# A change to a kernel

A Trainium2 kernel in raw Bass. Each change is traced through the code before it is run; then its result is given, and at the end why.

## The inputs

The reference program's inputs, by name, type and shape:

~~~text
x: float32 [2, 192, 64, 64]
L0_conv_w_qkv: float32 [576, 192]
L0_conv_b_qkv: float32 [576]
L0_conv_w_dw: float32 [576, 1, 3, 3]
L0_conv_b_dw: float32 [576]
L0_conv_w_proj: float32 [192, 192]
L0_conv_b_proj: float32 [192]
L0_conv_temperature: float32 [4, 1, 1]
L1_conv_ln_w: float32 [192]
L1_conv_ln_b: float32 [192]
L1_conv_Wq: float32 [192, 192]
L1_conv_Wk: float32 [192, 192]
L1_conv_Wv: float32 [192, 192]
L1_conv_w1: float32 [1]
L1_conv_w2: float32 [1]
~~~

## The kernel

This version passes the check below. Parts that the changes do not touch are left out, as marked.

~~~python
from contextlib import ExitStack
import concourse.bass as bass
from concourse import mybir
F32 = mybir.dt.float32
F16 = mybir.dt.float16
F32R = mybir.dt.float32r
ALU = mybir.AluOpType
ACT = mybir.ActivationFunctionType
AX_X = mybir.AxisListType.X
B, C, HH, WW = 2, 192, 64, 64
N = HH * WW
HEADS, HD = 4, 48
CT, CP = 2, 96
P = 128
HALF = 64
KR = HALF + HD
CH = 512
NCH = N // CH
KT = N // P
NB = 1024
NBL = N // NB
ROWS = CH // WW
TAPS = 9
PW = WW + 2
SPLIT = 256.0
ROOT = 16.0
SAFE = 60.0
REST = P - 2 * HD
TAIL = HD - REST
MOVES = 16 * (4 + 4 + 2 + 4)
TILES_PAIR = 3
PR = 4
PAIRS = B * HEADS // 2
# ... lines 34 to 43 stand in the diff
            return ctx.enter_context(nc.sbuf_tensor(name, shape, dt))
        def sem(name):
            return ctx.enter_context(nc.semaphore(name))
        NT = B * CT
        xin = sb("gn_x", [CP, NT, N])
        group = sb("gn_group", [CP, CP])
        stats = sb("gn_stats", [CP, NT, NCH, 6])
        mv = sb("gn_mv", [CP, NT, 2])
        mean = sb("gn_mean", [CP, NT])
        dev = sb("gn_dev", [CP, NT])
        var = sb("gn_var", [CP, NT])
        half = sb("gn_half", [CP, NT])
        y = sb("gn_y", [CP, NT])
        t = sb("gn_t", [CP, NT])
        ps = ctx.enter_context(nc.psum_tensor("gn_ps", [P, 2, CH], F32))
        x_in = [sem(f"gn_x_in{i}") for i in range(NT)]
# ... lines 60 to 67 left out
        with nc.Block() as block:
            @block.sync
            def _(sp):
                for i in range(NT):
                    sp.dma_start(xin[:, i, :], x[i // CT, (i % CT) * CP:(i % CT + 1) * CP, :]).then_inc(x_in[i], 16)
                    if i == 0:
                        sp.dma_start(group[:, :], consts["group"]).then_inc(group_in, 16)
                for i in range(NT):
                    sp.wait_ge(z_made, i + 1)
                    sp.dma_start(z_dram[i // CT, (i % CT) * CP:(i % CT + 1) * CP, :], xin[:, i, :]).then_inc(z_out, 16)
# ... lines 78 to 85 left out
            def _(pe):
                pe.wait_ge(group_in, 16)
                for k, src in enumerate((mean, var)):
                    pe.wait_ge(asked, k + 1)
                    pe.matmul(ps[0:CP, k, 0:NT], group[:, :], src[:, :], start=True, stop=True).then_inc(summed, 1)
            @block.vector
            def _(dve):
# ... lines 93 to 103 left out
                dve.tensor_copy(mean[:, :], mv[:, :, 0]).then_inc(asked, 1)
                dve.wait_ge(summed, 1)
                dve.wait_ge(asked, 1)
                link(dve.tensor_tensor(dev[:, :], mean[:, :], ps[0:CP, 0, 0:NT], ALU.subtract))
                link(dve.tensor_copy(mean[:, :], ps[0:CP, 0, 0:NT]))
                link(dve.tensor_tensor(dev[:, :], dev[:, :], dev[:, :], ALU.mult))
                dve.tensor_tensor(var[:, :], mv[:, :, 1], dev[:, :], ALU.add).then_inc(asked, 1)
                dve.wait_ge(summed, 2)
                dve.wait_ge(asked, 2)
                dve.tensor_scalar(var[:, :], ps[0:CP, 1, 0:NT], 1e-5, None, ALU.add).then_inc(pow_asked, 1)
                dve.wait_ge(powed, 2)
                dve.wait_ge(pow_asked, 1)
                link(dve.scalar_tensor_tensor(out=t[:, :], in0=var[:, :], scalar=-0.5, in1=y[:, :], op0=ALU.mult, op1=ALU.mult))
                link(dve.tensor_tensor(t[:, :], t[:, :], y[:, :], ALU.mult))
                link(dve.scalar_tensor_tensor(out=y[:, :], in0=t[:, :], scalar=1.5, in1=y[:, :], op0=ALU.add, op1=ALU.mult))
                for i in range(NT):
                    dve.tensor_scalar(xin[:, i, :], xin[:, i, :], mean[:, i:i + 1], y[:, i:i + 1],
                                      ALU.subtract, ALU.mult).then_inc(z_made, 1)
class Uses:
    def __init__(self, base):
        self.base, self.n = base, 0
# ... lines 125 to 131 stand in the diff
        def psum(name, shape):
            return ctx.enter_context(nc.psum_tensor(name, shape, F32))
        def sem(name):
            return ctx.enter_context(nc.semaphore(name))
        ZS = 4
        z = sb("z", [CP, ZS, CT, CH])
        w = sb("w", [CP, TILES_PAIR, CT, P])
        vec = sb("vec", [P, TILES_PAIR, TAPS + 2])
        pad = sb("pad", [KR, PW, PW])
        qk = sb("qk", [KR, N])
        vv = sb("vv", [KR, N])
        sq = sb("sq", [KR, N])
        ss = sb("ss", [P, 2, CH])
        nrm = sb("nrm", [P, 2, KT])
        nry = sb("nry", [P, 2, KT])
        nrt = sb("nrt", [P, 2, KT])
        mhalf = sb("mhalf", [P, 2, KT])
        u = sb("u", [KR, NB])
        hi = sb("hi", [KR, 2, NB], F16)
        lo = sb("lo", [KR, 2, NB], F16)
        q_a = sb("q_a", [P, 2, N], F16)
        k_a = sb("k_a", [P, 2, N], F16)
        q_b = sb("q_b", [P, 2, N // 2], F16)
        k_b = sb("k_b", [P, 2, N], F16)
        vt = sb("vt", [P, 2, KT, HALF])
        prob = sb("prob", [P, PR, NB])
        acc_s = sb("acc_s", [P, CH])
        rden = sb("rden", [P, CH])
# ... lines 160 to 166 stand in the diff
        root = sb("root", [P, B * HEADS])
        alpha = sb("alpha", [P, B * HEADS, 2])
        cura = sb("cura", [P, 2])
        cur = sb("cur", [P, 2])
        ps_s = psum("ps_s", [P, 2, NB])
        ps_a = psum("ps_a", [P, 2, CH])
        ps_h = psum("ps_h", [P, 2, CH])
        z_in = [sem(f"z_in{i}") for i in range(ZS)]
        w_in = [sem(f"w_in{i}") for i in range(TILES_PAIR)]
        const_in = sem("const_in")
        help_full = sem("help_full")
        help_free = sem("help_free")
        conv_op = sem("conv_op")
        sq_done = sem("sq_done")
        ss_out = sem("ss_out")
        ss_in = sem("ss_in")
        norm_asked = sem("norm_asked")
        powed = sem("powed")
        norm_op = sem("norm_op")
        rn_out = sem("rn_out")
        rn_in = sem("rn_in")
        unit_op = sem("unit_op")
        lo_done = sem("lo_done")
        split_in = [sem(f"split_in{i}") for i in range(2)]
        cur_set = sem("cur_set")
        scores = sem("scores")
# ... lines 193 to 198 stand in the diff
        zero_set = sem("zero_set")
        vt_set = sem("vt_set")
        vstep = sem("vstep")
# ... lines 202 to 214 stand in the diff
                                 w_qkv[tile]).then_inc(w_in[slot], 16)
                    for h in range(2):
                        sp.dma_start(vec[h * HALF:h * HALF + HD, slot, :], vecs[tile, h]).then_inc(w_in[slot], 16)
                def load_z(chunks, tile, batch, taken):
                    for c in chunks:
                        if taken is not None:
                            sp.wait_ge(help_full, taken + c % ZS)
# ... lines 222 to 227 stand in the diff
                        sp.dma_start(o_dram[g, :, j * NB + h * CH:j * NB + (h + 1) * CH],
                                     o_s[h * HALF:h * HALF + HD, j % 2, :]).then_inc(o_out, 16)
                    sp.wait_ge(o_out, 32 * (NBL * g + j + 1))
                    sp.sem_inc(o_stored, 1)
                def sums_out(free_needed, k):
                    sp.wait_ge(help_free, free_needed)
                    for q in range(2):
                        for h in range(2):
                            sp.dma_start(ss_dram[h:h + 1, q * N // 2:(q + 1) * N // 2].rearrange("o (c n) -> (o c) n", c=4),
                                         ss[h * (SUM_M - 1)::SUM_M, q, :]).then_inc(ss_out, 16)
                    sp.wait_ge(ss_out, 64 * k + 64)
                    sp.dma_start(nrm[:, :, :], ss_dram.rearrange("h (p t) -> p h t", p=P)).then_inc(ss_in, 16)
                def norms_out(k):
                    sp.wait_ge(norm_op, 5 * k + 5)
                    sp.dma_start(rn_dram.rearrange("h (p t) -> p h t", p=P), nry[:, :, :]).then_inc(rn_out, 16)
                    sp.wait_ge(rn_out, 16 * k + 16)
                    for h in range(2):
                        sp.dma_start(sq[h * HALF:h * HALF + HD, :],
                                     rn_dram[h:h + 1, :].partition_broadcast(HD)).then_inc(rn_in, 16)
                def split_out(slot, k, scores_needed):
                    if scores_needed is not None:
                        sp.wait_ge(scores, scores_needed)
                    for c in range(4):
                        cols = slice(c * NB, (c + 1) * NB)
                        half = slice(c * CH, (c + 1) * CH)
                        sp.wait_ge(unit_op, 8 * k + 2 * c + 2)
                        for dst, src in ((q_a[0:HD], hi[0:HD]), (q_a[HD:2 * HD], hi[0:HD]), (k_a[0:HD], hi[HALF:KR]),
                                         (k_a[2 * HD:P], hi[HALF:HALF + REST])):
                            sp.dma_start(dst[:, slot, cols], src[:, c % 2, :]).then_inc(split_in[c % 2], 16)
                        for r in range(4):
                            sp.dma_start(k_b[r * REST:r * REST + TAIL, slot, cols], hi[HALF + REST:KR, c % 2, :]).then_inc(split_in[c % 2], 16)
                        sp.wait_ge(lo_done, 4 * k + c + 1)
                        for dst, src in ((k_a[HD:2 * HD], lo[HALF:KR]), (q_a[2 * HD:P], lo[0:REST])):
                            sp.dma_start(dst[:, slot, cols], src[:, c % 2, :]).then_inc(split_in[c % 2], 16)
                        for r in range(4):
                            sp.dma_start(q_b[r * REST:r * REST + TAIL, slot, half], lo[REST:HD, c % 2, (r % 2) * CH:(r % 2 + 1) * CH]
                                         ).then_inc(split_in[c % 2], 16)
                sp.sem_inc(o_stored, 2)
                sp.wait_ge(zero_set, 1)
                for t in range(TILES_PAIR):
                    load_w(t, t)
                load_z(range(4), 0, 0, None)
                load_z(range(4, 8), 0, 0, 1)
                load_z(range(4), 1, 0, 5)
                sums_out(10, 0)
                load_z(range(4, 8), 1, 0, 11)
                norms_out(0)
                load_z(range(4), 2, 0, 15)
                split_out(0, 0, None)
                def pair(i, last):
                    base, g = USE_FIRST + i * USE_PAIR, 2 * i
                    if not last:
                        sp.wait_ge(conv_op, CONV_OPS * (3 * i + 2))
                        for t in range(2):
                            load_w(t, 3 * i + 3 + t)
                    load_z(range(4, 8), 3 * i + 2, i // 2, base + 1)
# ... lines 284 to 295 stand in the diff
                        sp.wait_ge(conv_op, CONV_OPS * (3 * i + 3))
# ... lines 297 to 312 stand in the diff
                pair(PAIRS - 1, True)
            @block.gpsimd
            def _(pool):
                pool.memset(w[:, :, :, :], 0.0)
# ... lines 317 to 322 stand in the diff
                pool.memset(vt[:, :, :, HD:HD + 1], 1.0).then_inc(vt_set, 1)
                def prepare(k, convs):
                    pool.wait_ge(conv_op, CONV_OPS * convs)
                    for c in range(4):
                        cols = slice(c * NB, (c + 1) * NB)
                        pool.tensor_tensor(sq[:, cols], qk[:, cols], qk[:, cols], ALU.mult).then_inc(sq_done, 1)
                    pool.wait_ge(norm_asked, k + 1)
                    pool.tensor_tensor(nry[:, :, :], nrm[:, :, :], mhalf[:, :, :], ALU.pow).then_inc(powed, 1)
                    for c in range(4):
                        pool.wait_ge(unit_op, 8 * k + 2 * c + 2)
                        pool.tensor_tensor(lo[:, c % 2, :], u[:, :], hi[:, c % 2, :], ALU.subtract).then_inc(lo_done, 1)
                pool.wait_ge(zero_set, 3)
                pool.wait_ge(root_asked, 1)
                pool.tensor_tensor(root[:, :], root[:, :], half_t[:, :], ALU.pow).then_inc(rooted, 1)
                prepare(0, 1)
                def pair(i, last):
# ... lines 339 to 361 left out
            def _(pe):
                def project(slot, tile, c, use):
                    n, bank = use
                    helper_free(n)
                    pe.wait_ge(z_in[c % ZS], 16 * (2 * tile + c // ZS + 1))
                    for t in range(CT):
                        ins = pe.matmul(ps_h[0:KR, bank, :], w[:, slot, t, 0:KR], z[:, c % ZS, t, :],
                                        start=(t == 0), stop=(t == CT - 1))
                    ins.then_inc(help_full, 1)
                def helper_free(n):
                    if not isinstance(n, int) or n >= 2:
                        pe.wait_ge(help_free, n - 1)
                def sums(q, k, use):
                    n, bank = use
                    helper_free(n)
                    pe.wait_ge(sq_done, 4 * k + 2 * q + 2)
                    for c in range(4):
                        ins = pe.matmul(ps_h[c * SUM_M:(c + 1) * SUM_M, bank, :], ones_blk[0:KR, HALF - SUM_M + 1:HALF + 1],
                                        sq[:, (4 * q + c) * CH:(4 * q + c + 1) * CH], start=True, stop=True)
                    ins.then_inc(help_full, 1)
                def transpose_v(q, use):
                    n, bank = use
                    helper_free(n)
                    for m4 in range(4):
# ... lines 386 to 396 stand in the diff
                for c in range(8):
                    project(0, 0, c, uses.next())
                for q in range(2):
                    sums(q, 0, uses.next())
                pe.wait_ge(w_in[1], 48)
                for c in range(8):
                    project(1, 1, c, uses.next())
                pe.wait_ge(conv_op, CONV_OPS * 2)
                for q in range(8):
                    transpose_v(q, uses.next())
                def score(slot, g, a):
                    if a == 0:
                        for c in range(2):
                            pe.wait_ge(split_in[c], MOVES * 2 * (g + 1))
                    for n in (a, a + 1):
                        j, m = n // KT, n % KT
                        pe.wait_ge(exped, STEPS * g + n + 1)
                        for h in range(2):
                            cols = slice(j * NB + h * CH, j * NB + (h + 1) * CH)
# ... lines 416 to 422 left out
                                      q_b[r:r + TAIL, slot, j * CH:(j + 1) * CH], start=False, stop=True).then_inc(scores, 1)
                def head(slot, g, base, prep, last=False):
                    uses = Uses(base)
                    def weigh(a):
                        j, m = a // KT, a % KT
                        pe.wait_ge(exped, STEPS * g + a + 3)
                        if m == 0:
                            pe.wait_ge(acc_free, NBL * g + j + 1)
                        for h in range(2):
                            ins = pe.matmul(ps_a[h * HALF:(h + 1) * HALF, j % 2, :], vt[:, slot, m, :],
                                            prob[:, a % PR, h * CH:(h + 1) * CH], start=(m == 0), stop=(m == KT - 1))
                        ins.then_inc(pv_done, 1)
                    for a in range(0, STEPS, 2):
                        if a + 2 < STEPS:
                            score(slot, g, a + 2)
# ... lines 438 to 452 stand in the diff
                            if m == 3:
                                pe.wait_ge(w_in[2], 48 * (i + 1))
                            project(2, 3 * i + 2, (m - 3) // 2, uses.next())
                        if j == 1 and m in (18, 22):
                            sums((m - 18) // 4, 2 * i + 1, uses.next())
                        if j == 3 and m in range(16, 32, 2):
                            transpose_v((m - 16) // 2, uses.next())
                    head(0, 2 * i, USE_FIRST + i * USE_PAIR, prep)
                def odd(i, last):
                    def prep(j, m, uses):
                        if last:
                            return
                        if j == 0 and m in range(3, 19, 2):
                            if m == 3:
                                pe.wait_ge(w_in[0], 48 * (i + 2))
                            project(0, 3 * i + 3, (m - 3) // 2, uses.next())
                        if j == 1 and m in (18, 20):
                            sums((m - 18) // 2, 2 * i + 2, uses.next())
                        if j == 1 and m in range(22, 30):
                            if m == 22:
                                pe.wait_ge(w_in[1], 48 * (i + 2))
                            project(1, 3 * i + 4, m - 22, uses.next())
                        if j == 3 and m in range(16, 32, 2):
                            if m == 16:
                                pe.wait_ge(conv_op, CONV_OPS * (3 * i + 5))
                            transpose_v((m - 16) // 2, uses.next())
                    head(1, 2 * i + 1, USE_FIRST + i * USE_PAIR + USE_EVEN, prep, last)
                pe.wait_ge(help_free, USE_FIRST)
# ... lines 481 to 487 left out
            def _(dve):
                def full(n):
                    dve.wait_ge(help_full, n + 1)
                def evac_project(slot, c, use):
                    n, bank = use
                    full(n)
                    rows = slice(1 + c * ROWS, 1 + (c + 1) * ROWS)
                    dve.tensor_scalar(pad[:, rows, 1:WW + 1], ps_h[0:KR, bank, :].rearrange("p (r c) -> p r c", c=WW),
                                      vec[0:KR, slot, 0:1], None, ALU.add).then_inc(help_free, 1)
                def conv(slot, dst, tiles, n_free, first=0, end=CONV_OPS):
                    dve.wait_ge(help_free, n_free)
                    for op in range(first, end):
# ... lines 500 to 503 left out
                        out = dst[:, h * N // 2:(h + 1) * N // 2].rearrange("p (r c) -> p r c", c=WW)
# ... lines 505 to 512 left out
                def evac_sums(q, use):
                    n, bank = use
                    full(n)
                    dve.tensor_copy(ss[:, q, :], ps_h[:, bank, :]).then_inc(help_free, 1)
# ... lines 517 to 521 left out
                def norms(k):
                    dve.wait_ge(norm_asked, k + 1)
                    dve.wait_ge(powed, k + 1)
                    dve.tensor_copy(cura[:, :], alpha[:, bass.ds(k, 1), :].rearrange("p o h -> p (o h)"))
# ... lines 526 to 535 left out
                def split(k, chunks=range(4)):
                    dve.wait_ge(rn_in, 32 * k + 32)
                    for c in chunks:
                        cols = slice(c * NB, (c + 1) * NB)
# ... lines 540 to 543 left out
                        for h in range(2):
                            r = slice(h * HALF, h * HALF + HD)
                            ins = dve.tensor_tensor(u[r, :], qk[r, cols], sq[r, cols], ALU.mult)
                        ins.then_inc(unit_op, 1)
                        dve.wait_ge(unit_op, 8 * k + 2 * c + 1)
                        if c >= 2 or not (isinstance(k, int) and k == 0):
                            dve.wait_ge(split_in[c % 2], MOVES * (2 * k + c // 2))
                        dve.tensor_copy(hi[:, c % 2, :], u[:, :]).then_inc(unit_op, 1)
                def evac_vt(slot, q, use):
                    n, bank = use
                    full(n)
                    dve.tensor_copy(vt[:, slot, q * 4:(q + 1) * 4, 0:HD],
                                    ps_h[:, bank, :].rearrange("p (m d) -> p m d", d=P)[:, :, slot * HALF:slot * HALF + HD]
                                    ).then_inc(help_free, 1)
                def set_cur(slot, g):
                    dve.wait_ge(vstep, 4)
                    if not (isinstance(g, int) and g == 0):
                        dve.wait_ge(exped, STEPS * (g - 1) + 3)
                    dve.tensor_copy(cur[:, slot:slot + 1], tabs[:, bass.ds(g, 1)]).then_inc(cur_set, 1)
                def copy_acc(g, j):
# ... lines 564 to 575 stand in the diff
                dve.wait_ge(const_in, 16 * NCONST)
                dve.tensor_scalar(tabs[:, :], temp[:, :], -1.0, None, ALU.mult).then_inc(vstep, 1)
                dve.wait_ge(vstep, 1)
                dve.tensor_tensor(tabs[:, :], tabs[:, :], temp[:, :], ALU.max).then_inc(vstep, 1)
                dve.wait_ge(vstep, 2)
                dve.tensor_scalar(root[:, :], tabs[:, :], 1e-30, None, ALU.max).then_inc(root_asked, 1)
                dve.tensor_scalar(tabs[:, :], tabs[:, :], -1.0, SAFE, ALU.mult, ALU.add).then_inc(vstep, 1)
                dve.wait_ge(vstep, 3)
                dve.tensor_scalar(tabs[:, :], tabs[:, :], 0.0, None, ALU.min).then_inc(vstep, 1)
                set_cur(0, 0)
                dve.memset(u[:, :], 0.0).then_inc(vstep, 1)
                dve.wait_ge(vstep, 5)
                dve.wait_ge(rooted, 1)
                dve.tensor_scalar(alpha[:, :, 1], root[:, :], ROOT, None, ALU.mult)
                dve.reciprocal(root[:, :], root[:, :]).then_inc(vstep, 1)
                dve.wait_ge(vstep, 6)
# ... lines 592 to 597 left out
                for c in range(8):
                    evac_project(0, c, uses.next())
                conv(0, qk, 0, 8)
                for q in range(2):
                    evac_sums(q, uses.next())
                dve.wait_ge(w_in[1], 48)
                for c in range(8):
                    evac_project(1, c, uses.next())
# ... lines 606 to 610 left out
                conv(1, vv, 1, 18, 8, 11)
                split(0, (1,))
                conv(1, vv, 1, 18, 11, 14)
                split(0, (2,))
                conv(1, vv, 1, 18, 14, 17)
                split(0, (3,))
                conv(1, vv, 1, 18, 17, CONV_OPS)
                dve.wait_ge(vt_set, 2)
                for q in range(8):
                    evac_vt(0, q, uses.next())
                def even(i):
                    uses = Uses(USE_FIRST + i * USE_PAIR)
                    g = 2 * i
                    set_cur(1, g + 1)
                    dve.wait_ge(w_in[2], 48 * (i + 1))
                    for c in range(8):
# ... lines 627 to 647 stand in the diff
                    if not last:
                        set_cur(0, g + 1)
                        dve.wait_ge(w_in[0], 48 * (i + 2))
                        for c in range(8):
# ... lines 652 to 658 stand in the diff
                        dve.wait_ge(w_in[1], 48 * (i + 2))
                        for c in range(8):
                            evac_project(1, c, uses.next())
                            if c == 4:
                                norms_ask(g + 1)
# ... lines 664 to 670 stand in the diff
                        conv(1, vv, 3 * i + 4, v_uses, 4, 7)
                        split(g + 1, (1,))
                        conv(1, vv, 3 * i + 4, v_uses, 7, 10)
                        split(g + 1, (2,))
                        conv(1, vv, 3 * i + 4, v_uses, 10, 13)
# ... lines 676 to 688 stand in the diff
                even(PAIRS - 1)
                odd(PAIRS - 1, True)
def layer1(nc, x, o_dram, weights, consts, m_dram, r_dram, res_dram, q_dram, out):
    with ExitStack() as ctx:
        def sb(name, shape, dt=F32, scope=None):
            return (scope or ctx).enter_context(nc.sbuf_tensor(name, shape, dt))
        def psum(name, shape):
            return ctx.enter_context(nc.psum_tensor(name, shape, F32))
        def sem(name):
            return ctx.enter_context(nc.semaphore(name))
        QB = 1024
        NQ = N // QB
        RB = KT
        GR = 4
        NG = KT // GR
        TR = 3
# ... lines 705 to 707 left out
        MX, CO = 2 * NQ + 1, 4
        RT = 2 * C // P
        gp = sb("gp", [P, CT, N])
        g = gp[0:CP, :, :]
        prob = [gp[:, s, :] for s in range(2)]
        vb = sb("vb", [P, N])
        rn = sb("rn", [P, N])
# ... lines 715 to 725 left out
        group = sb("group1", [CP, CP])
        meanm = sb("meanm", [CP, CP])
        ident = sb("ident1", [P, P])
# ... lines 729 to 745 left out
        with ExitStack() as first:
            xg = sb("xg", [CP, CT, N], F32, first)
# ... lines 748 to 750 left out
        kst = sb("kst", [P, RT, N], F32R)
# ... lines 752 to 762 left out
        const_in = sem("const_in1")
# ... lines 764 to 795 left out
        exped = sem("exped1")
# ... lines 797 to 808 left out
        NCONST = 9
# ... lines 810 to 813 left out
        def turn(b, row, at):
            return TU * (RB * b + row) - 1 + at
        def turn_bank(at):
            return (at + TR - 1) % TR
        with nc.Block() as block:
            @block.sync
            def _(sp):
                for dst, src in ((wp, weights["wp"]), (wq, weights["wq"]), (wk, weights["wk"]), (wv, weights["wv"])):
                    sp.dma_start(dst[:, :, :], src).then_inc(const_in, 16)
                sp.dma_start(pvec[:, :, :], weights["pvec"]).then_inc(const_in, 16)
                sp.dma_start(mixw[:, :], weights["mix"].partition_broadcast(P)).then_inc(const_in, 16)
                sp.dma_start(group[:, :], consts["group"]).then_inc(const_in, 16)
                sp.dma_start(meanm[:, :], consts["mean"]).then_inc(const_in, 16)
                sp.dma_start(ident[:, :], consts["ident"]).then_inc(const_in, 16)
                sp.sem_inc(ot_stored, 2)
                def image(b):
                    if b:
                        sp.wait_ge(w_done, 4 + NG * RB * b)
                    for c in range(NCH):
# ... lines 833 to 836 left out
                        for buf, src in ((o_buf, o_dram[b]), (x_buf, x[b])):
# ... lines 838 to 850 left out
                    sp.dma_start(rn[0:CP, :], r_dram.partition_broadcast(CP)).then_inc(r_in, 16)
# ... lines 852 to 877 left out
                    def load_q(row, s):
                        sp.wait_ge(s_full, b * USE + PRO + NQ * (row - 1))
                        sp.dma_start(qs[:, s, :, :].bitcast(F32), q_dram[:, bass.ds(row * P, P)].rearrange("(t p) n -> p t n", p=P)
                                     ).then_inc(qs_in[s], 16)
                    def load_res(row, s):
                        sp.wait_ge(ot_stored, RB * b + row + 1)
                        sp.dma_start(res[:, s, :, :], res_dram[b, :, bass.ds(row * P, P)].rearrange("(t p) n -> p t n", p=CP)
                                     ).then_inc(res_in[s], 16)
                    def store(row, s, at=2):
                        sp.wait_ge(t_free, TR + turn(b, row + 1, at) + 1)
                        sp.dma_start(out[b, :, bass.ds(row * P, P)].rearrange("(t p) n -> p t n", p=CP),
# ... lines 889 to 909 left out
                for b in range(B):
                    image(b)
            @block.gpsimd
            def _(pool):
# ... lines 914 to 917 left out
                for b in range(B):
# ... lines 919 to 931 left out
            def _(act):
                act.wait_ge(const_in, 16 * NCONST)
                act.activation(mix[:, 0:2], mixw[:, :], ACT.Exp).then_inc(mix_exp, 1)
                for b in range(B):
# ... lines 936 to 971 left out
                    def exp_piece(row, s, c, at=None):
                        act.wait_ge(mx_op, MX * (RB * b + row) + 2 * c + 2)
                        if at is not None:
                            act.wait_ge(t_full, turn(b, row - 2, at) + 1)
# ... lines 976 to 982 left out
                    def high_group(row, j, at):
                        act.wait_ge(t_full, turn(b, row, at) + 1)
                        act.wait_ge(w_done, NG * (RB * b + row) + j + 1)
                        act.activation(at_hi[:, j % 4, :], ps_t[:, turn_bank(at), :], ACT.Copy).then_inc(hi_made, 1)
# ... lines 987 to 1030 left out
            def _(pe):
                pe.wait_ge(const_in, 16 * NCONST)
# ... lines 1033 to 1038 left out
                for b in range(B):
# ... lines 1040 to 1056 left out
                    for j, src in enumerate((0, 2)):
                        pe.wait_ge(stat, (STAT + NCH) * b + NCH + (2 if j == 0 else 6))
                        pe.matmul(ps_o[0:CP, j * 8:j * 8 + CT], group[:, :], gst[:, src, :], start=True, stop=True).then_inc(f_full, 1)
# ... lines 1060 to 1103 left out
                    def transpose_group(row, s, j, at):
                        pe.wait_ge(t_free, turn(b, row, at) + 1)
                        if j % 2 == 0:
                            pe.wait_ge(p_made, NQ * (RB * b + row) + j // 2 + 1)
                        for m in range(GR):
                            cols = slice((j * GR + m) * P, (j * GR + m + 1) * P)
                            ins = pe.transpose(ps_t[:, turn_bank(at), m * P:(m + 1) * P], prob[s][:, cols], ident[:, :])
                        ins.then_inc(t_full, 1)
                    def weigh_group(row, j, at):
                        pe.wait_ge(t_free, TR + turn(b, row, at) + 1)
# ... lines 1114 to 1121 left out
                    def turn_output(row, at):
                        pe.wait_ge(ob_made, RB * b + row + 2)
                        pe.wait_ge(t_free, turn(b, row + 1, at) + 1)
                        for t in range(CT):
                            ins = pe.transpose(ps_t[0:CP, turn_bank(at), t * P:(t + 1) * P], ob[:, t * CP:(t + 1) * CP], ident[:, :])
# ... lines 1127 to 1152 left out
            def _(dve):
# ... lines 1154 to 1156 left out
                dve.wait_ge(const_in, 16 * NCONST)
# ... lines 1158 to 1164 left out
                mix_step(dve.reciprocal(mix[:, 3:4], mix[:, 2:3]))
# ... lines 1166 to 1176 left out
                for b in range(B):
                    n = [0]
                    st = [(STAT + NCH) * b]
                    def full():
                        n[0] += 1
                        dve.wait_ge(s_full, b * USE + n[0])
                        return (n[0] - 1) % 2
# ... lines 1184 to 1187 left out
                    for c in range(NCH):
                        s = c % 4
                        cols = slice(c * CH, (c + 1) * CH)
                        i = full()
# ... lines 1192 to 1223 left out
                    for c in range(NCH):
                        cols = slice(c * CH, (c + 1) * CH)
                        i = full()
# ... lines 1227 to 1232 left out
                    for c in range(NCH):
                        i = full()
# ... lines 1235 to 1249 left out
                    def low_qv(c):
                        i = full()
# ... lines 1252 to 1256 left out
                        i = full()
# ... lines 1258 to 1271 left out
                    def maximum(row, s, c):
                        at = MX * (RB * b + row)
                        dve.wait_ge(s_full, b * USE + PRO + NQ * row + c + 1)
                        dve.tensor_reduce(nmx[:, c:c + 1], ps_s[:, c % 2, :], AX_X, ALU.max, negate=True).then_inc(mx_op, 1)
                        dve.wait_ge(mx_op, at + 2 * c + 1)
                        dve.tensor_scalar(nbias[:, s, c:c + 1], nmx[:, c:c + 1], mix[:, 6:7], None, ALU.mult).then_inc(mx_op, 1)
                        if c == NQ - 1:
                            dve.wait_ge(mx_op, at + 2 * NQ)
                            dve.tensor_reduce(nbmin[:, s:s + 1], nbias[:, s, :], AX_X, ALU.min).then_inc(mx_op, 1)
                    def coefficients(row, s):
                        at = CO * (RB * b + row)
                        dve.wait_ge(fac_made, RB * b + row + 1)
                        dve.tensor_tensor(part[:, :], fac[:, s, :], sums[:, s, :], ALU.mult).then_inc(c_op, 1)
                        dve.wait_ge(c_op, at + 1)
                        dve.tensor_reduce(total[:, :], part[:, :], AX_X, ALU.add).then_inc(c_op, 1)
                        dve.wait_ge(c_op, at + 2)
                        dve.reciprocal(total[:, :], total[:, :]).then_inc(c_op, 1)
                        dve.wait_ge(c_op, at + 3)
                        dve.tensor_scalar(coef[:, s, :], fac[:, s, :], total[:, 0:1], mix[:, 4:5], ALU.mult, ALU.mult).then_inc(c_op, 1)
                        dve.wait_ge(c_op, at + 4)
# ... lines 1292 to 1296 left out
                    def low_group(row, j, at):
                        dve.wait_ge(hi_made, NG * (RB * b + row) + j + 1)
                        dve.tensor_tensor(at_lo[:, j % 4, :], ps_t[:, turn_bank(at), :], at_hi[:, j % 4, :].bitcast(F32),
# ... lines 1300 to 1305 left out
                    def add_output(row, s, j, at):
                        dve.wait_ge(t_full, turn(b, row + 1, at) + 1)
                        dve.wait_ge(res_in[s], 16 * (RB // 2 * b + j + 1))
                        dve.wait_ge(ot_stored, RB * b + row + 1)
                        dve.tensor_tensor(ot[:, s, :, :], ps_t[0:CP, turn_bank(at), 0:CT * P].rearrange("p (t n) -> p t n", t=CT),
# ... lines 1311 to 1341 left out
                            maximum(t + 1, 1 - s, 2)
                        low(7)
                        if new:
                            maximum(t + 1, 1 - s, 3)
                    for c in range(NQ):
                        maximum(0, 0, c)
                    slot(0, 0, 0, -1, True, True)
                    slot(1, 1, 0, 0, True, True)
                    with dve.Fori(0, RB // 2 - 2) as r:
                        slot(2 * r + 2, 0, r, 1, True, True)
                        slot(2 * r + 3, 1, r, 1, True, True)
                    slot(RB - 2, 0, RB // 2 - 2, 1, True, True)
                    slot(RB - 1, 1, RB // 2 - 2, 1, False, True)
                    slot(RB, 0, RB // 2 - 1, 1, False, False)
                    copy_output(RB - 1)
# ... lines 1357 to 1373 stand in the diff
def kernel(x, L0_conv_w_qkv, L0_conv_b_qkv, L0_conv_w_dw, L0_conv_b_dw, L0_conv_w_proj, L0_conv_b_proj,
           L0_conv_temperature, L1_conv_ln_w, L1_conv_ln_b, L1_conv_Wq, L1_conv_Wk, L1_conv_Wv, L1_conv_w1, L1_conv_w2):
    import numpy as np
    import concourse.bacc as bacc
    from concourse.bass_utils import run_bass_kernel_spmd
    order = [block for pair in TILE_BLOCKS for block in pair]
    def by_tile(w):
        t = np.asarray(w).reshape(12, HD, -1)[order].reshape(6, 2, HD, -1)
        return np.concatenate([t, t])
    def transposed(w):
        return np.ascontiguousarray(np.asarray(w).T.reshape(CT, CP, -1).transpose(1, 0, 2))
    def by_output(w):
        return np.asarray(w).reshape(CT, CP, -1).transpose(1, 0, 2)
    def channels(v):
        return np.asarray(v).reshape(CT, CP).T
    w_qkv = by_tile(L0_conv_w_qkv).reshape(12, 2, HD, CT, CP).transpose(0, 4, 3, 1, 2)
    vecs = np.concatenate([by_tile(L0_conv_b_qkv), by_tile(L0_conv_w_dw), by_tile(L0_conv_b_dw)], axis=3)
    temperature = np.asarray(L0_conv_temperature).reshape(1, HEADS)
    f = np.float32
    ch = np.arange(CP)
    rows = np.arange(P)
    block_of = np.where(rows % HALF < HD, rows // HALF, -1)
    inputs = {
        "x": np.asarray(x).reshape(B, C, N),
        "w_qkv": w_qkv,
        "vecs": vecs,
        "temperature": np.concatenate([temperature, temperature], axis=1),
        "wp": transposed(L0_conv_w_proj),
        "wq": by_output(L1_conv_Wq),
        "wk": by_output(L1_conv_Wk),
        "wv": transposed(L1_conv_Wv),
        "pvec": np.stack([channels(L0_conv_b_proj), channels(L1_conv_ln_w), channels(L1_conv_ln_b)], axis=2),
        "mix": np.concatenate([np.asarray(L1_conv_w1), np.asarray(L1_conv_w2)]).reshape(1, 2),
        "group": ((ch[:, None] // 6 == ch[None, :] // 6) / 6.0).astype(f),
# ... lines 1408 to 1414 stand in the diff
    for name, value in inputs.items():
        value = np.ascontiguousarray(value)
        arrays[f"in_{name}"] = value
        aps[name] = nc.dram_tensor(f"in_{name}", value.shape, mybir.dt.from_np(value.dtype), kind="ExternalInput").ap()
    out = nc.dram_tensor("out", [B, C, N], F32, kind="ExternalOutput").ap()
    build(nc, aps, out)
    result = run_bass_kernel_spmd(nc, [arrays], core_ids=[0])
    return result.results[0]["out"].reshape(B, C, HH, WW)
~~~

## The check

Each version is built for the chip and then run in the instruction-level simulator with its race detector on. The run must end, and the outputs must be finite and agree with the reference within bounds. A version can fail by a data race, a semaphore race, a deadlock, NaN or inf, wrong values, a read of memory that it has not written, or a refusal by the build. The simulator fills memory that was never written with NaN and refuses most reads of bytes that still belong to an earlier tile. The race detector takes semaphore waits and drains, with what follows from them, as order. Queue order serves between TensorE's matmuls and transposes, except in the row-tile case below; on another engine it does not order a compute instruction's write after an earlier compute instruction's read, whatever the distance. It also counts as data races, when nothing orders them, two engines on one PSUM bank and 32-partition quadrant, reads included; two matmuls from different row tiles of one tiling mode into one bank and quadrant; and two Pool instructions in which different Q7 cores both read or both write the same 16 partitions, the cores being counted from each operand's start partition. A wait on an engine's compute instruction covers its earlier compute instructions. Most reads of SBUF or PSUM bytes last written under another tensor's name are refused, padding included.

## Change 1, to the kernel above

~~~diff
--- before.py
+++ after.py
@@ -34,10 +34,9 @@
 CONV_OPS = 2 * TAPS
 SUM_M = 32
 USE_FIRST = 8 + 2 + 8 + 8
-USE_EVEN = 8 + 2 + 8 + 4
-USE_ODD = 8 + 2 + 8 + 8 + 4
+USE_EVEN = 8 + 2 + 8
+USE_ODD = 8 + 2 + 8 + 8
 USE_PAIR = USE_EVEN + USE_ODD
-DEN_AT = {1: 16, 2: 8, 3: 12}
 def group_norm_and_store(nc, x, consts, z_dram):
     with ExitStack() as ctx:
         def sb(name, shape, dt=F32):
@@ -125,7 +124,7 @@
     def next(self):
         self.n += 1
         return self.base + self.n - 1, (self.n - 1) % 2
-def layer0(nc, z_dram, w_qkv, vecs, temperature, consts, ss_dram, rn_dram, o_dram):
+def layer0(nc, z_dram, w_qkv, vecs, temperature, consts, ss_dram, rn_dram, den_dram, o_dram):
     with ExitStack() as ctx:
         def sb(name, shape, dt=F32):
             return ctx.enter_context(nc.sbuf_tensor(name, shape, dt))
@@ -160,7 +159,6 @@
         o_s = sb("o_s", [P, 2, CH])
         ident = sb("ident", [P, P])
         ones_blk = sb("ones_blk", [P, P])
-        den_sel = sb("den_sel", [P, P])
         temp = sb("temp", [P, B * HEADS])
         tabs = sb("tabs", [P, B * HEADS])
         half_t = sb("half_t", [P, B * HEADS])
@@ -193,6 +191,9 @@
         exped = sem("exped")
         pv_done = sem("pv_done")
         acc_free = sem("acc_free")
+        den_out = sem("den_out")
+        den_in = sem("den_in")
+        den_over = sem("den_over")
         o_op = sem("o_op")
         o_out = sem("o_out")
         o_stored = sem("o_stored")
@@ -202,13 +203,12 @@
         root_asked = sem("root_asked")
         rooted = sem("rooted")
         STEPS = NBL * KT
-        NCONST = 4
+        NCONST = 3
         with nc.Block() as block:
             @block.sync
             def _(sp):
                 sp.dma_start(ident[:, :], consts["ident"]).then_inc(const_in, 16)
                 sp.dma_start(ones_blk[:, :], consts["ones_blk"]).then_inc(const_in, 16)
-                sp.dma_start(den_sel[:, :], consts["den_sel"]).then_inc(const_in, 16)
                 sp.dma_start(temp[:, :], temperature.partition_broadcast(P)).then_inc(const_in, 16)
                 def load_w(slot, tile):
                     sp.dma_start(w[:, slot, :, :].rearrange("p c (h o) -> p c h o", h=2)[:, :, :, 0:HD],
@@ -222,6 +222,16 @@
                         sp.dma_start(z[:, c % ZS, :, :],
                                      z_dram[batch, :, c * CH:(c + 1) * CH].rearrange("(t p) n -> p t n", p=CP)
                                      ).then_inc(z_in[c % ZS], 16)
+                def denominators(g, j):
+                    at = NBL * g + j
+                    sp.wait_ge(acc_free, at + 3)
+                    sp.dma_start(den_dram[bass.ds(g, 1), j * NB:(j + 1) * NB].rearrange("o (h n) -> (o h) n", h=2),
+                                 acc_s[HD::HALF, :]).then_inc(den_out, 16)
+                    sp.wait_ge(den_out, 16 * (at + 1))
+                    for h in range(2):
+                        sp.dma_start(rden[h * HALF:h * HALF + HD, :],
+                                     den_dram[bass.ds(g, 1), j * NB + h * CH:j * NB + (h + 1) * CH].partition_broadcast(HD)
+                                     ).then_inc(den_in, 16)
                 def store_block(g, j):
                     sp.wait_ge(o_op, NBL * g + j + 2)
                     for h in range(2):
@@ -284,12 +294,16 @@
                     if not last:
                         nxt = (i + 1) // 2
                         load_z(range(4), 3 * i + 3, nxt, base + 5)
+                    denominators(g, 0)
                     store_block(g, 0)
-                    sums_out(base + 11, g + 1)
+                    sums_out(base + 10, g + 1)
                     norms_out(g + 1)
+                    denominators(g, 1)
                     store_block(g, 1)
                     split_out(1, g + 1, 2 * STEPS * g + 1)
+                    denominators(g, 2)
                     store_block(g, 2)
+                    denominators(g, 3)
                     store_block(g, 3)
                     base, g = base + USE_EVEN, g + 1
                     if not last:
@@ -297,16 +311,20 @@
                         load_w(2, 3 * i + 5)
                         load_z(range(4, 8), 3 * i + 3, nxt, base + 1)
                         load_z(range(4), 3 * i + 4, nxt, base + 5)
+                    denominators(g, 0)
                     store_block(g, 0)
                     if not last:
-                        sums_out(base + 11, g + 1)
-                        load_z(range(4, 8), 3 * i + 4, nxt, base + 12)
+                        sums_out(base + 10, g + 1)
+                        load_z(range(4, 8), 3 * i + 4, nxt, base + 11)
                         norms_out(g + 1)
+                    denominators(g, 1)
                     store_block(g, 1)
                     if not last:
-                        load_z(range(4), 3 * i + 5, nxt, base + 16)
+                        load_z(range(4), 3 * i + 5, nxt, base + 15)
                         split_out(0, g + 1, 2 * STEPS * g + 1)
+                    denominators(g, 2)
                     store_block(g, 2)
+                    denominators(g, 3)
                     store_block(g, 3)
                 with sp.Fori(0, PAIRS - 1) as i:
                     pair(i, False)
@@ -317,6 +335,7 @@
                 pool.memset(vec[:, :, :], 0.0).then_inc(zero_set, 1)
                 pool.memset(pad[:, :, :], 0.0).then_inc(zero_set, 1)
                 pool.memset(half_t[:, :], 0.5)
+                pool.memset(rden[:, :], 1.0)
                 pool.memset(mhalf[:, :, :], -0.5).then_inc(zero_set, 1)
                 pool.memset(vt[:, :, :, HD:HALF], 0.0).then_inc(vt_set, 1)
                 pool.wait_ge(vt_set, 1)
@@ -386,11 +405,6 @@
                         m = q * 4 + m4
                         ins = pe.transpose(ps_h[:, bank, m4 * P:m4 * P + KR], vv[:, m * P:(m + 1) * P], ident[0:KR, 0:KR])
                     ins.then_inc(help_full, 1)
-                def denominators(g, j, use):
-                    n, bank = use
-                    helper_free(n)
-                    pe.wait_ge(acc_free, NBL * g + j + 3)
-                    pe.matmul(ps_h[:, bank, :], den_sel[:, :], acc_s[:, :], start=True, stop=True).then_inc(help_full, 1)
                 uses = Uses(0)
                 pe.wait_ge(const_in, 16 * NCONST)
                 pe.wait_ge(w_in[0], 48)
@@ -438,15 +452,12 @@
                         elif not last:
                             score(1 - slot, g + 1, 0)
                         if a == 0:
-                            pe.wait_ge(help_free, base - 1)
+                            pe.wait_ge(help_free, base)
                         weigh(a)
                         weigh(a + 1)
                         for n in (a, a + 1):
                             j, m = n // KT, n % KT
                             prep(j, m, uses)
-                            if j >= 1 and m == DEN_AT[j]:
-                                denominators(g, j - 1, uses.next())
-                    denominators(g, NBL - 1, uses.next())
                 def even(i):
                     def prep(j, m, uses):
                         if j == 0 and m in range(3, 19, 2):
@@ -564,12 +575,13 @@
                     dve.wait_ge(pv_done, STEPS * g + KT * (j + 1))
                     dve.wait_ge(o_op, NBL * g + j + 1)
                     dve.tensor_copy(acc_s[:, :], ps_a[:, j % 2, :]).then_inc(acc_free, 1)
-                def finish(g, j, use):
-                    n, bank = use
-                    full(n)
-                    dve.reciprocal(rden[:, :], ps_h[:, bank, :]).then_inc(help_free, 1)
-                    dve.wait_ge(help_free, n + 1)
-                    dve.wait_ge(o_stored, NBL * g + j + 1)
+                def finish(g, j):
+                    at = NBL * g + j
+                    dve.wait_ge(acc_free, at + 3)
+                    dve.wait_ge(den_in, 32 * (at + 1))
+                    dve.reciprocal(rden[:, :], rden[:, :]).then_inc(den_over, 1)
+                    dve.wait_ge(den_over, at + 1)
+                    dve.wait_ge(o_stored, at + 1)
                     dve.tensor_tensor(o_s[:, j % 2, :], acc_s[:, :], rden[:, :], ALU.mult).then_inc(o_op, 1)
                 dve.sem_inc(acc_free, 2)
                 dve.sem_inc(o_op, 1)
@@ -627,21 +639,21 @@
                         evac_project(2, c, uses.next())
                     conv(2, qk, 3 * i + 2, uses.base + uses.n)
                     copy_acc(g, 0)
-                    finish(g, 0, uses.next())
+                    finish(g, 0)
                     for q in range(2):
                         evac_sums(q, uses.next())
                     norms_ask(g + 1)
                     norms(g + 1)
                     copy_acc(g, 1)
-                    finish(g, 1, uses.next())
+                    finish(g, 1)
                     split(g + 1)
                     copy_acc(g, 2)
-                    finish(g, 2, uses.next())
+                    finish(g, 2)
                     dve.wait_ge(pv_done, STEPS * g + 1)
                     for q in range(8):
                         evac_vt(1, q, uses.next())
                     copy_acc(g, 3)
-                    finish(g, 3, uses.next())
+                    finish(g, 3)
                 def odd(i, last):
                     uses = Uses(USE_FIRST + i * USE_PAIR + USE_EVEN)
                     g = 2 * i + 1
@@ -652,7 +664,7 @@
                             evac_project(0, c, uses.next())
                         conv(0, qk, 3 * i + 3, uses.base + uses.n)
                     copy_acc(g, 0)
-                    finish(g, 0, uses.next())
+                    finish(g, 0)
                     if not last:
                         for q in range(2):
                             evac_sums(q, uses.next())
@@ -664,7 +676,7 @@
                         v_uses = uses.base + uses.n
                         norms(g + 1)
                     copy_acc(g, 1)
-                    finish(g, 1, uses.next())
+                    finish(g, 1)
                     if not last:
                         conv(1, vv, 3 * i + 4, v_uses, 0, 4)
                         split(g + 1, (0,))
@@ -676,13 +688,13 @@
                         split(g + 1, (3,))
                         conv(1, vv, 3 * i + 4, v_uses, 13, CONV_OPS)
                     copy_acc(g, 2)
-                    finish(g, 2, uses.next())
+                    finish(g, 2)
                     if not last:
                         dve.wait_ge(pv_done, STEPS * g + 1)
                         for q in range(8):
                             evac_vt(0, q, uses.next())
                     copy_acc(g, 3)
-                    finish(g, 3, uses.next())
+                    finish(g, 3)
                 with dve.Fori(0, PAIRS - 1) as i:
                     even(i)
                     odd(i, False)
@@ -1357,17 +1369,18 @@
                     add_output(RB - 1, 1, RB // 2 - 1, 0)
 TILE_BLOCKS = [(0, 4), (8, 9), (1, 5), (2, 6), (10, 11), (3, 7)]
 def build(nc, a, out):
-    consts = {k: a[k] for k in ("group", "mean", "ident", "ones_blk", "den_sel")}
+    consts = {k: a[k] for k in ("group", "mean", "ident", "ones_blk")}
     z_dram = nc.dram_tensor("z_scratch", [B, C, N], F32, kind="Internal").ap()
     ss_dram = nc.dram_tensor("ss_scratch", [2, N], F32, kind="Internal").ap()
     rn_dram = nc.dram_tensor("rn_scratch", [2, N], F32, kind="Internal").ap()
+    den_dram = nc.dram_tensor("den_scratch", [B * HEADS, N], F32, kind="Internal").ap()
     o_dram = nc.dram_tensor("o_scratch", [B * HEADS, HD, N], F32, kind="Internal").ap()
     m_dram = nc.dram_tensor("m_scratch", [1, N], F32, kind="Internal").ap()
     r_dram = nc.dram_tensor("r_scratch", [1, N], F32, kind="Internal").ap()
     res_dram = nc.dram_tensor("res_scratch", [B, C, N], F32, kind="Internal").ap()
     q_dram = nc.dram_tensor("q_scratch", [4 * C, N], F32, kind="Internal").ap()
     group_norm_and_store(nc, a["x"], consts, z_dram)
-    layer0(nc, z_dram, a["w_qkv"], a["vecs"], a["temperature"], consts, ss_dram, rn_dram, o_dram)
+    layer0(nc, z_dram, a["w_qkv"], a["vecs"], a["temperature"], consts, ss_dram, rn_dram, den_dram, o_dram)
     o_by_image = o_dram.rearrange("(b h) d n -> b (h d) n", b=B)
     layer1(nc, a["x"], o_by_image, {k: a[k] for k in ("wp", "wq", "wk", "wv", "pvec", "mix")}, consts, m_dram, r_dram,
            res_dram, q_dram, out)
@@ -1408,7 +1421,6 @@
         "mean": np.full((CP, CP), 1.0 / C, f),
         "ident": np.eye(P, dtype=f),
         "ones_blk": ((block_of[:, None] == block_of[None, :]) & (block_of[:, None] >= 0)).astype(f),
-        "den_sel": (rows[:, None] == (rows[None, :] // HALF) * HALF + HD).astype(f),
     }
     nc = bacc.Bacc("TRN2", target_bir_lowering=False, num_devices=1)
     arrays, aps = {}, {}
~~~

### Trace

1. Hunks in order.
- Constants: `USE_EVEN` 22→18, `USE_ODD` 32→26, `DEN_AT` gone.
- `layer0` gains `den_dram`; `den_sel` goes.
- Semaphores `den_out`, `den_in`, `den_over` are added; `NCONST` 4→3 and one DMA goes.
- SP gains `denominators(g, j)` over `acc_s`, `den_dram`, `rden`. Eight calls are placed per pair; the `sums_out` and `load_z` thresholds drop by one.
- Pool: `memset(rden, 1.0)`.
- PE: `denominators` and its calls go; the wait at a==0 goes from `base - 1` to `base`.
- DVE: `finish` loses its use, takes `den_in`, and inverts `rden` in place.
- `build`: a DRAM scratch [8, 4096]; `den_sel` is gone from consts and inputs.

2. Constants first. DMAs on `const_in` are ident, ones_blk, temp: 3, and `NCONST = 3`. The only printed readers of `den_sel` were the removed matmul and load. The waits at 48 are met only by all three.

3. Use counts. An even head has 8 `project`, 2 `sums`, 8 `transpose_v` = 18. An odd head has 8+2+8+8 = 26. PE and DVE take them in the same order. `Uses.next` gives a bank by local parity; 26, 18 and 26 are all even, so bank = n mod 2 across heads. PE's `helper_free(n)` waits for n-1 releases, that is use n-2, the same bank. Pair 0: even 26..43, odd 44..69; pair 1 starts at 70 = 26+44. The last odd head has no uses and no waiter on them beyond its base.

4. Does SP's threshold match? In an even head, `sums_out(base + 10, ...)`: uses base..base+9 end with the second `evac_sums`, so help_free is base+10 exactly. In an odd head it is the same. `load_z(range(4, 8), 3i+4, base + 11)`: chunk 0 of that tile is use base+10, so full ≥ base+11. `base + 15`: chunk 4 is use base+14, full ≥ base+15. The next pair's `base + 1` covers chunk 0 at use base. Each z slot is overwritten only after its reader.

5. PE's `pe.wait_ge(help_free, base)`. Previously the last use before a head after the first was the denominator one, so base-1 covered `evac_vt`. Now the last use is `evac_vt` q=7, and base is needed. Head 1: base 44, releases 44 after `evac_vt(1, 7)`. Can it deadlock? DVE reaches these after `finish(g, 2)` and `pv_done ≥ STEPS*g + 1`; PE has issued all eight transposes by j=3, m=30, before the next head. `finish(g, 2)` needs SP's round trip, which depends on `acc_free` and earlier SP work only. The wait can be met.

6. Values through `denominators`. `acc_s[HD::HALF, :]` is partitions 48 and 112, shape [2, 512]. The destination `den_dram[g, j*1024:(j+1)*1024]` as (h n) is [2, 512]. Row h comes back from columns j*1024 + h*512 into `rden` partitions 64h..64h+47. The old selector put row 64h+48 on every row of half h, so the needed rows agree. The source with a partition step in dim 0 has the form of `ss[h * (SUM_M - 1)::SUM_M, q, :]`, and dim 0 is where the Trainium skill ("SBUF — State Buffer") puts the partitions. The last dims are contiguous.

7. Are rows 48..63 and 112..127 of `rden` read unwritten? `dve.reciprocal(rden[:, :], rden[:, :])` covers 128 rows. Pool's memset puts 1.0 there and 1/1 stays 1. The memset lies before the `mhalf` memset that raises `zero_set` to 3; Pool waits for 3, then does `rooted`. DVE waits `rooted` before any `copy_acc`, and SP's writes of `rden` follow `acc_free` from DVE. Both are ordered after the memset.

8. Semaphore arithmetic, at = 4g+j. `acc_free` starts at 2; the copy number at raises it to at+3. First trip: SP waits 3, den_out 16, then two loads, den_in 32; DVE waits 32, den_over 1, o_stored ≥ 1 (start 2), then o_op goes 1→2. A middle trip, at=13: acc_free 16, den_out 224, den_in 448, den_over 14. Last, at=31: acc_free 34, den_out 512, den_in 1024, den_over 32. The two loads share den_in, but the next pair of loads cannot start before copy at+1, which follows the wait for the full count. The DMA page of the Trainium skill warns of partial counts from overlapping DMAs; here every wait names the sum of everything issued.

9. Is `acc_s` overwritten under the SP read? `copy_acc` at+1 waits `o_op ≥ at+2`, raised by the multiply of `finish(at)`, which came after den_in; the loads were issued after SP's `wait_ge(den_out, 16 * (at + 1))`. Ordered. Is `rden` overwritten under the multiply at-1? SP's write follows copy at, which waited `o_op ≥ at+1`, the completion of multiply at-1. Ordered too. The DRAM read after write has the den_out wait, which the skill requires between dependent DMAs.

10. Same-engine reads on DVE: the multiply reads `acc_s` after `wait_ge(acc_free, at + 3)` and `rden` after `wait_ge(den_over, at + 1)`. The overwrite of `o_s[:, j % 2]` follows o_stored ≥ at+1, that is store at-2. The removed `full(n)` ordered nothing else visible.

11. SP is one queue, so walk an even head against DVE. SP: z loads, den 0, store 0, sums_out, norms_out, den 1, store 1, split_out, den 2, store 2, den 3, store 3. DVE: projects and conv, copy/finish 0, evac_sums, ask, norms, copy/finish 1, split, copy/finish 2, evac_vt, copy/finish 3. The orders correspond. The z chunks 4..7 are loaded before den 0, so the conv ahead of copy 0 can end.

12. Odd head: SP loads z up to `base + 5`, den 0, store 0, sums_out, load_z (base+11..14), norms_out, den 1. DVE's `norms_ask` comes at c == 4, needing chunk 4, which SP loads once use base+10 is full; the load of chunk 7 needs use base+13, c=3, earlier than c=4. PE's j=2 weigh needs copy 0 and j=3 needs copy 1, both ahead of split. No cycle. In the last odd head only den/store alternate with copy/finish.

13. Removed PE waits: the denominator matmul waited for `acc_free`. The bank of `ps_a` is still guarded by `pe.wait_ge(acc_free, NBL * g + j + 1)`, copy at-2 of the same bank. `vv` read by the transposes is rewritten by the conv only after `evac_vt` saw them full, or after the head's earlier evacuations.

14. Build questions: `bass.ds(g, 1)` on dim 0 of `den_dram` with rearrange and `partition_broadcast`. `rn_dram[h:h + 1, :].partition_broadcast(HD)` has the same shape with a static offset; `o_dram[g, ...]` and `q_dram[:, bass.ds(...)]` show runtime offsets in DRAM. The combination should only carry an offset; it is not seen elsewhere. SBUF shrinks by `den_sel`; three semaphores are added, against the 256 on the core, of which some are reserved.

15. Weighing: no fault was found. The riskiest new access is the DMA write of `rden` against the previous multiply, closed by `dve.wait_ge(o_op, NBL * g + j + 1)` in `copy_acc`; next is the vt read, closed by the new `pe.wait_ge(help_free, base)`. The small remaining doubt is the dynamic broadcast source. The forecast is a pass.

Verdict before the run: it passes the check (chance of passing: 88 in 100).

### Result

The version passed the check. It also gave the right result on a Trainium2 chip.

## Why change 1 passed

A near version failed with a data race:

~~~text
RaceCondition: Single-core race (core 0)
READ(vt) without proper synchronization with prior op WRITE(vt) which is DVE instruction #691, but this READ is only synchronized with DVE instructions through #690.
Prior Instruction I-10722 : DVE TensorCopy wait:S[help_full]>=176 out=[dt.float32@vt_set+3840:[[4096, 128], [64, 4], [1, 48]]] in=[dt.float32@ps_h_set+576:[[1024, 128], [128, 4], [1, 48]]]  update:S[help_free]++1
[cut]
~~~

From that version to this one:

~~~diff
--- before.py
+++ after.py
@@ -453,5 +453,5 @@
                             score(1 - slot, g + 1, 0)
                         if a == 0:
-                            pe.wait_ge(help_free, base - 1)
+                            pe.wait_ge(help_free, base)
                         weigh(a)
                         weigh(a + 1)
~~~

The most fragile place is the hand-over of `vt` from DVE to PE. The last helper use of every head but the final one, which has none, is now `evac_vt` q=7, because the denominator use that followed it is gone. `weigh` reads `vt`, and the first `weigh(a)` of a head comes after `pe.wait_ge(help_free, base)`. That wait covers every release up to use base-1.

The near version waited for `base - 1`. Its message fits this exactly. The write waits for `help_full` 176, so it is use 175 = 26 + 44*3 + 17, the q=7 copy of the last even head. Offset 3840 = 2048 + 28*64 is slot 1, m=28; the input offset 576 = 512 + 64 is bank 1, second half. The next base is 176, so 175 releases leave this one copy out: synchronized through #690, not #691.

The message cuts the reader; it is likely a j=0 `weigh` matmul of g=7. There the `acc_free` wait is 29, the copy of block 26, which DVE issues before `evac_vt`. Only j=1 waits for 30, a later copy.

The rule comes from the message and the stated check: a cross-engine read needs a wait covering the write. The count comes from the code. In the earlier kernel the denominator release took the last place, so `base - 1` already covered q=7.

The trace in hindsight. Step 5 decided it: it found that the last use is now `evac_vt` q=7 and that `base` is needed, with head 1 at base 44. The near version's run confirms it. Recounted, step 3 (18, 26, even parity), step 4 (10, 11, 15), step 8 (224, 448, 512, 1024) and step 9 agree with the code. One number in step 1 is false: `USE_ODD` was 8 + 2 + 8 + 8 + 4 = 30 before the change, not 32. Nothing rests on it, since the new value 26 is right. Step 15 ranked the `rden` write above the `vt` read; the near run shows the latter failing, while a variant without the `rden` order is not run. Step 14 left the runtime offset with `partition_broadcast` as a guess; the passing build and the correct chip result settle that it is accepted and works here. The passing version has no second fault named by the trace.

To carry over. When a change removes the last counted use before a hand-over, recount every threshold that was one short of the total: check which instruction now makes the final increment and whether a reader needs it.
